# A change to a kernel

A Trainium2 kernel in raw Bass. Each change is traced through the code before it is run; then its result is given, and at the end why.

## The inputs

The reference program's inputs, by name, type and shape:

~~~text
L0_attn_hidden_states: float32 [8, 1024, 128]
L0_attn_norm_w: float32 [128]
L0_attn_norm_b: float32 [128]
L0_attn_in_proj_w: float32 [512, 128]
L0_attn_conv_w: float32 [256, 1, 4]
L0_attn_conv_b: float32 [256]
L0_attn_x_proj_w: float32 [96, 256]
L0_attn_dt_proj_w: float32 [256, 64]
L0_attn_dt_proj_b: float32 [256]
L0_attn_A_log: float32 [256, 16]
L0_attn_D: float32 [256]
L0_attn_out_proj_w: float32 [128, 256]
L0_ffn_mix_kernel: float32 [3, 128]
L0_ffn_W1: float32 [9, 128, 32]
L0_ffn_b1: float32 [9, 32]
L0_ffn_W2: float32 [9, 32, 128]
L0_ffn_b2: float32 [9, 128]
L0_ffn_Wo1: float32 [128, 32]
L0_ffn_bo1: float32 [32]
L0_ffn_Wo2: float32 [32, 9]
L0_ffn_bo2: float32 [9]
L0_ffn_gamma: float32 [128]
L0_ffn_beta: float32 [128]
~~~

## The kernel

This version passes the check below. Parts that the changes do not touch are left out, as marked.

~~~python
import numpy as np
import concourse.bass as bass
from concourse import mybir
from contextlib import ExitStack
f32 = mybir.dt.float32
bf16 = mybir.dt.bfloat16
ALU = mybir.AluOpType
ACT = mybir.ActivationFunctionType
AX = mybir.AxisListType
BATCH, SEQ, DM = 8, 1024, 128
DI, DS, DC, DR = 256, 16, 4, 64
PATHS, PW = 9, 32
P = 128
TILES = SEQ // P
HALF = SEQ // 2
TQ = HALF // P
BLK = DI // P
DG, DW = DI // 32, 32
NG = DS // 4
UNITS = 2 * DG
XR = 4
# ... lines 22 to 28 stand in the diff
class Steps:
    def __init__(self, eng, sem, total):
        self.eng, self.sem, self.total, self.k, self.g = eng, sem, total, 0, 0
    def begin(self, g):
        self.g, self.k = g, 0
    def did(self, ins):
        self.k += 1
        ins.then_inc(self.sem, 1)
    def wait(self):
        need(self.eng, self.sem, self.g * self.total + self.k)
    def end(self):
        assert self.k == self.total, (self.k, self.total)
def build(nc, x_in, wxz_in, convw_in, convb_in, normw_in, normb_in, xpw_in, dtw_in, dtb_in, alog_in, dpar_in,
# ... lines 42 to 46 left out
    with ExitStack() as ctx:
        def sb(name, shape, dt=f32):
            return ctx.enter_context(nc.sbuf_tensor(name, shape, dt))
        def ps(name, shape, dt=f32):
            return ctx.enter_context(nc.psum_tensor(name, shape, dt))
        def sem(name):
            return ctx.enter_context(nc.semaphore(name))
        wxz = sb("wxz", [P, 2 * DI])
# ... lines 55 to 60 left out
        dtb = sb("dtb", [P, BLK])
        a_neg = sb("a_neg", [P, DG * NG])
        dpar = sb("dpar", [P, BLK])
        wo = sb("wo", [P, BLK, DM])
        mix = sb("mix", [P, 3])
        w1 = sb("w1", [P, PATHS * PW + PW])
        b1 = sb("b1", [P, 3])
        w2 = sb("w2", [P, 3, DM])
        wo2 = sb("wo2", [P, PATHS])
        bo2 = sb("bo2", [P, PATHS])
        gamma = sb("gamma", [P, DM])
        beta = sb("beta", [P, DM])
        ident = sb("ident", [P, P])
        selrep = sb("selrep", [P, 4, P])
        sel32 = sb("sel32", [P, 4, DW])
        seld = sb("seld", [P, BLK, 4, DW])
        ssum = sb("ssum", [P, DW])
        pathsel = sb("pathsel", [PATHS, 3, P], bf16)
        desc = sb("desc", [P, PATHS])
        xt = sb("xt", [P, TILES, DM])
        ht = sb("ht", [P, SEQ])
        xpad = sb("xpad", [P, DC - 1 + SEQ])
        sp_ln = sb("sp_ln", [P, SEQ])
        sp_t = sb("sp_t", [P, SEQ])
        xd = sb("xd", [DR + 2 * DS, SEQ])
        dtv = [sb(f"dtv{q}", [P, BLK, SEQ]) for q in range(2)]
        duv = [sb(f"duv{q}", [P, BLK, SEQ]) for q in range(2)]
        u = [sb(f"u{q}", [P, BLK, SEQ]) for q in range(2)]
        zs = sb("zs", [P, 2, DG, P])
        b_rep = [sb(f"b_rep{h}", [P, NG, HALF]) for h in range(2)]
        c_rep = [sb(f"c_rep{h}", [P, NG, HALF]) for h in range(2)]
        decay = sb("decay", [P, 2, NG, HALF])
        st = sb("st", [P, XR, NG, HALF])
        h_last = sb("h_last", [P, DG, NG])
        g = sb("g", [P, DG, P])
        g_blk = sb("g_blk", [P, BLK, TQ, P])
        s = sb("s", [P, TILES, DM])
        x1 = sb("x1", [P, TILES, DM])
        x1t = sb("x1t", [P, SEQ + 2])
        xm = sb("xm", [P, SEQ])
        hid = sb("hid", [P, 3, HALF])
        pathsel32 = xm[0:PATHS, 0:3 * P]
        oh_t = sb("oh_t", [PATHS, HALF], bf16)
        bn = [sb(f"bn{k}", [P, TILES, 6]) for k in range(2)]
# ... lines 105 to 115 stand in the diff
        x_loaded = sem("x_loaded")
        ln0_var = sem("ln0_var")
        ln0_log = sem("ln0_log")
        ln0_rough = sem("ln0_rough")
        ln0_done = sem("ln0_done")
        a_full = sem("a_full")
        a_free = sem("a_free")
        conv_done = sem("conv_done")
        u_ready = sem("u_ready")
# ... lines 125 to 131 stand in the diff
        c_loaded = [sem(f"c_loaded{h}") for h in range(2)]
        pre_step = sem("pre_step")
        post_step = sem("post_step")
        dt_rep_full = sem("dt_rep_full")
        du_rep_full = sem("du_rep_full")
        decay_done = sem("decay_done")
# ... lines 138 to 141 left out
        ysum_done = sem("ysum_done")
        gate_done = sem("gate_done")
# ... lines 144 to 150 stand in the diff
        ln1_done = sem("ln1_done")
# ... lines 152 to 158 stand in the diff
        LOADS = [(wxz, wxz_in), (convw, convw_in), (convb, convb_in), (normw, normw_in), (normb, normb_in),
                 (xpw, xpw_in), (dtw, dtw_in), (dtb, dtb_in), (a_neg, alog_in), (dpar, dpar_in), (wo, wo_in),
                 (mix, mix_in), (w1, w1_in), (b1, b1_in), (w2, w2_in), (wo2, wo2_in), (bo2, bo2_in),
                 (gamma, gamma_in), (beta, beta_in), (ident, ident_in), (selrep, selrep_in), (sel32, sel32_in),
                 (ssum, ssum_in), (desc, desc_in)]
        LOADED = 16 * (len(LOADS) + 1)
# ... lines 165 to 174 left out
        def _(sp):
            def reached(sem, count):
                need(sp, sem, count)
            def load_bc(counts, q, h, loaded_by):
                for which, rep, sem_, used in ((0, b_rep, b_loaded, dbu_done), (1, c_rep, c_loaded, cmul_done)):
                    reached(used, counts[loaded_by])
                    for n in range(4):
                        rows = bc_dram[q, which].rearrange("(g n) t -> n g t", n=4)[n, :, h * HALF:(h + 1) * HALF]
                        sp.dma_start(rep[h][32 * n:32 * n + 32, :, :],
                                     rows.unsqueeze(0).broadcast_to([32, NG, HALF])).then_inc(sem_[h], 16)
            def reshuffle(gates, projected):
                reached(gate_done, gates)
                reached(b_full, projected)
                for tq in range(TQ):
                    for j in range(4):
                        sp.dma_start(g_blk[32 * j:32 * j + 32, :, tq, :],
                                     g[32 * tq:32 * tq + 32, :, :].rearrange("d (c j) t -> d j c t", j=4)[:, j]
                                     ).then_inc(g_moved, 16)
            for dst, src in LOADS:
                full = tuple(slice(None) for _ in dst.shape)
                sp.dma_start(dst[full], src).then_inc(w_loaded, 16)
            sp.dma_start(pathsel32, pathsel_in).then_inc(w_loaded, 16)
            def body(b, q, main, pre, post):
                counts = dict(transposed=NA * b + 2, half_read=UNITS * b, gates_before=4 * b, projected_0=NB * b - NB + 1,
                              xd_ready=NA * (b + 1) + 8, rows_read=64 * b, rows_stored=32 * (b + 2),
                              half_read_next=UNITS * b + DG, gates_0=4 * b + 2, projected_1=NB * b - NB + 2,
                              out_before=b, stored=16 * b)
                if not isinstance(b, int):
                    counts = {k: sp.to_reg(c) for k, c in counts.items()}
                for v in range(UNITS):
# ... lines 205 to 215 stand in the diff
                        for which in range(2):
                            sp.dma_start(bc_dram[1 - q, which], xd[DR + DS * which:DR + DS * which + DS, :]
                                         ).then_inc(bc_stored, 16)
                        reached(bc_stored, counts["rows_stored"])
# ... lines 220 to 229 stand in the diff
            sp.wait_ge(out_stored, 16 * BATCH)
            sp.wait_ge(bc_stored, 32 * BATCH)
        @block.tensor
        def _(pe):
            pe.wait_ge(w_loaded, LOADED)
            pe.wait_ge(tables_ready, 2)
            mm = nc.tensor.matmul
# ... lines 237 to 251 stand in the diff
                   start=True, stop=True).then_inc(du_rep_full, 1)
            def sum_states(b, q, v):
                h, dg = v // DG, v % DG
                k, col = dg // 4, (dg % 4) * P
                pe.wait_ge(cmul_done, UNITS * b + v + 1)
                if dg % 4 == 0:
                    need(pe, gate_done, 4 * b + 2 * h + k - 1)
                for n in range(NG + 1):
                    for tq in range(TQ):
                        o = y_bank[k][32 * tq:32 * tq + 32, col:col + P]
                        if n == 0:
                            t0 = h * HALF + tq * P
                            last = mm(o, seld[:, k, dg % 4, :], u[q][:, k, t0:t0 + P], start=True, stop=False)
                        else:
                            last = mm(o, ssum[:, :], st[:, v % XR, n - 1, tq * P:(tq + 1) * P],
                                      start=False, stop=n == NG)
                last.then_inc(ysum_done, 1)
# ... lines 269 to 295 stand in the diff
                            job_a(c, h)
                            for t in range(TQ):
# ... lines 298 to 310 stand in the diff
                            for k in range(BLK):
# ... lines 312 to 375 stand in the diff
            act.wait_ge(w_loaded, LOADED)
            nc.scalar.activation(a_neg[:, :], a_neg[:, :], ACT.Exp).then_inc(a_exp, 1)
            act.wait_ge(tables_ready, 2)
            def rough_rsqrt(g_, buf, var, log, rough):
                act.wait_ge(var, g_ + 1)
# ... lines 381 to 479 stand in the diff
                        pool.wait_ge(scan_done, NG * w + NG)
                        if h == 0:
                            pool.wait_ge(h_saved, DG * b + dg + 1)
                        if dg == 0:
# ... lines 484 to 493 stand in the diff
            pool.wait_ge(w_loaded, LOADED)
            program(pool, body)
        @block.vector
        def _(dve):
            tt, ts, stt = nc.vector.tensor_tensor, nc.vector.tensor_scalar, nc.vector.scalar_tensor_tensor
            before = Steps(dve, pre_step, PRE_STEPS)
            after = Steps(dve, post_step, POST_STEPS)
            nc.vector.memset(xpad[:, 0:DC - 1], 0.0)
            nc.vector.memset(x1t[:, 0:1], 0.0)
            nc.vector.memset(x1t[:, SEQ + 1:SEQ + 2], 0.0)
            nc.vector.memset(hid[:, 2, :], 0.0).then_inc(tables_ready, 1)
            dve.wait_ge(w_loaded, LOADED)
            dve.wait_ge(a_exp, 1)
            ts(a_neg[:, :], a_neg[:, :], -1.0, None, ALU.mult)
            nc.vector.tensor_copy(pathsel[:, :, :], pathsel32.rearrange("p (k n) -> p k n", k=3))
            for k in range(BLK):
                last = ts(seld[:, k, :, :], sel32[:, :, :], dpar[:, k:k + 1], None, ALU.mult)
            last.then_inc(tables_ready, 1)
            dve.wait_ge(tables_ready, 2)
            def statistics(steps, buf, src):
                mean, diff, var2, _, veps = sm[buf][0:5]
                for t in range(TILES):
                    last = nc.vector.bn_stats(bn[buf][:, t, :], src[:, t, :])
                steps.did(last)
                steps.wait()
# ... lines 519 to 521 left out
                steps.wait()
# ... lines 523 to 525 left out
                steps.wait()
                return tt(veps[:, :], diff[:, :], var2[:, :], ALU.add)
            def refine(steps, buf):
                _, q_, _, _, veps, _, r0, r = sm[buf]
                steps.did(tt(q_[:, :], r0[:, :], r0[:, :], ALU.mult))
                steps.wait()
                steps.did(tt(q_[:, :], q_[:, :], veps[:, :], ALU.mult))
                steps.wait()
                steps.did(ts(q_[:, :], q_[:, :], -0.5, 1.5, ALU.mult, ALU.add))
                steps.wait()
                steps.did(tt(r[:, :], r0[:, :], q_[:, :], ALU.mult))
                steps.wait()
            def normalise(buf, dst, src):
                mean, r = sm[buf][0], sm[buf][7]
                for t in range(TILES):
                    last = ts(dst[:, t, :], src[:, t, :], mean[:, t:t + 1], r[:, t:t + 1], ALU.subtract, ALU.mult)
                return last
            def body(b, q, main, pre, post):
                c = b + 1
                for v in range(UNITS):
                    if main:
                        h, dg, w, r = v // DG, v % DG, UNITS * b + v, v % XR
                        dve.wait_ge(du_rep_full, w + 1)
                        need(dve, ysum_done, w - XR + 1)
                        if dg == 0:
# ... lines 551 to 556 stand in the diff
                        for n in range(NG):
                            dve.wait_ge(decay_done, NG * w + n + 1)
                            nc.vector.tensor_tensor_scan(st[:, r, n, :], decay[:, v % 2, n, :], st[:, r, n, :],
                                                         h_last[:, dg, n:n + 1] if h else 0.0,
                                                         ALU.mult, ALU.add).then_inc(scan_done, 1)
                        if h == 0:
                            dve.wait_ge(scan_done, NG * w + NG)
                            nc.vector.tensor_copy(h_last[:, dg, :], st[:, r, :, HALF - 1]).then_inc(h_saved, 1)
                    gates = {6: (b, 0, 0), 10: (b, 0, 1), 14: (b, 1, 0), 2: (b - 1, 1, 1)}
                    if v in gates and (post if v == 2 else main):
                        o, gh, k = gates[v]
                        dve.wait_ge(ysum_done, UNITS * o + DG * gh + 4 * k + 4)
                        dve.wait_ge(a_free, NA * o + 16)
# ... lines 570 to 586 stand in the diff
                        for i in (1, 2):
                            before.wait()
# ... lines 589 to 610 stand in the diff
                        h = 0 if v == 15 else 1
                        if h == 0:
# ... lines 613 to 643 stand in the diff
                                     ALU.is_equal))
                        after.wait()
                        after.did(tt(sc[1][:, :, :], sc[1][:, :, :], desc[:, :].unsqueeze(1).broadcast_to(wide),
                                     ALU.mult))
                        after.wait()
                        after.did(nc.vector.tensor_reduce(scm[1][:, :], sc[1][:, :, :], AX.X, ALU.max))
# ... lines 650 to 674 stand in the diff
                        after.wait()
                        after.did(tt(s[:, :, :], s[:, :, :], gamma[:, :].unsqueeze(1).broadcast_to([P, TILES, DM]),
                                     ALU.mult))
                        after.wait()
                        dve.wait_ge(x1b_ready, b)
# ... lines 680 to 685 stand in the diff
                        after.end()
            program(dve, body)
def kernel(**inputs):
# ... lines 689 to 693 left out
    F = _np.float32
    def blocks(v):
        return v.reshape((2, 128) + v.shape[1:]).swapaxes(0, 1)
    w1 = _np.zeros((128, 320), F)
    w1[:, 0:288] = A["ffn_W1"].transpose(1, 0, 2).reshape(128, 288)
    w1[:, 288:320] = A["ffn_Wo1"]
    b1 = _np.zeros((384,), F)
    b1[0:288] = A["ffn_b1"].reshape(288)
    b1[288:320] = A["ffn_bo1"]
    w2 = _np.zeros((384, 128), F)
    w2[0:288] = A["ffn_W2"].reshape(288, 128)
    w2[288:297] = A["ffn_b2"]
    wo2 = _np.zeros((128, 9), F)
# ... lines 707 to 709 left out
    selrep = _np.zeros((128, 4, 4, 32), F)
    sel32 = _np.zeros((128, 4, 32), F)
    ssum = _np.zeros((4, 32, 32), F)
    pathsel = _np.zeros((9, 384), F)
# ... lines 714 to 758 left out
~~~

## The check

Each version is built for the chip and then run in the instruction-level simulator with its race detector on. The run must end, and the outputs must be finite and agree with the reference within bounds. A version can fail by a data race, a semaphore race, a deadlock, NaN or inf, wrong values, a read of memory that it has not written, or a refusal by the build. The simulator fills memory that was never written with NaN and refuses most reads of bytes that still belong to an earlier tile. The race detector takes semaphore waits and drains, with what follows from them, as order. Queue order serves between TensorE's matmuls and transposes, except in the row-tile case below; on another engine it does not order a compute instruction's write after an earlier compute instruction's read, whatever the distance. It also counts as data races, when nothing orders them, two engines on one PSUM bank and 32-partition quadrant, reads included; two matmuls from different row tiles of one tiling mode into one bank and quadrant; and two Pool instructions in which different Q7 cores both read or both write the same 16 partitions, the cores being counted from each operand's start partition. A wait on an engine's compute instruction covers its earlier compute instructions. Most reads of SBUF or PSUM bytes last written under another tensor's name are refused, padding included.

## Change 1, to the kernel above

~~~diff
--- before.py
+++ after.py
@@ -22,7 +22,7 @@
 EPS = 1e-5
 NA = 16
 NB = 22
-PRE_STEPS, POST_STEPS = 17, 34
+PRE_STEPS, POST_STEPS = 13, 34
 def need(eng, sem, count):
     if not isinstance(count, int) or count > 0:
         eng.wait_ge(sem, count)
@@ -105,11 +105,11 @@
         sm = [[sb(f"sm{k}_{i}", [P, TILES]) for i in range(8)] for k in range(2)]
         sc = [sb(f"sc{i}", [P, TQ, PATHS]) for i in range(3)]
         scm = [sb(f"scm{i}", [P, TQ]) for i in range(2)]
-        dt_bank = [ps(f"dt_bank{i}", [P, HALF]) for i in range(2)]
+        dt_bank = ps("dt_bank", [P, HALF])
         du_bank = [ps(f"du_bank{i}", [P, HALF]) for i in range(2)]
         y_bank = [ps(f"y_bank{i}", [P, 4 * P]) for i in range(2)]
         bank_a = ps("bank_a", [P, 512])
-        bank_b = ps("bank_b", [P, 512])
+        banks_b = [ps(f"bank_b{i}", [P, 512]) for i in range(2)]
         w_loaded = sem("w_loaded")
         tables_ready = sem("tables_ready")
         a_exp = sem("a_exp")
@@ -125,7 +125,10 @@
         sp_abs = sem("sp_abs")
         sp_exp = sem("sp_exp")
         sp_log = sem("sp_log")
-        sp_used = sem("sp_used")
+        sp_round = sem("sp_round")
+        sp_small = sem("sp_small")
+        sp_big = sem("sp_big")
+        sp_sum = sem("sp_sum")
         dt_ready = sem("dt_ready")
         bc_stored = sem("bc_stored")
         b_loaded = [sem(f"b_loaded{h}") for h in range(2)]
@@ -144,7 +147,7 @@
         g_moved = sem("g_moved")
         xr_loaded = sem("xr_loaded")
         b_full = sem("b_full")
-        b_free = sem("b_free")
+        b_free = [sem(f"b_free{i}") for i in range(2)]
         ln_var = [None] + [sem(f"ln{k}_var") for k in (1, 2, 3)]
         ln_log = [None] + [sem(f"ln{k}_log") for k in (1, 2, 3)]
         ln_rough = [None] + [sem(f"ln{k}_rough") for k in (1, 2, 3)]
@@ -152,7 +155,6 @@
         xmix_done = sem("xmix_done")
         oh_ready = sem("oh_ready")
         oh_copied = sem("oh_copied")
-        s2_done = sem("s2_done")
         x1b_ready = sem("x1b_ready")
         out_ready = sem("out_ready")
         out_stored = sem("out_stored")
@@ -205,11 +207,11 @@
                     if v == 0 and pre:
                         reached(a_full, counts["transposed"])
                         sp.dma_start(xt[:, :, :], x_tok[b + 1]).then_inc(x_loaded, 16)
+                    if v == 3 and post:
+                        reshuffle(counts["gates_before"], counts["projected_0"])
                     if v == 3 and main:
                         load_bc(counts, q, 1, "half_read")
-                    if v == 3 and post:
-                        reshuffle(counts["gates_before"], counts["projected_0"])
-                    if v == 10 and pre:
+                    if v == 9 and pre:
                         reached(a_free, counts["xd_ready"])
                         reached(b_loaded[1], counts["rows_read"])
                         reached(c_loaded[1], counts["rows_read"])
@@ -220,10 +222,10 @@
                         load_bc(counts, 1 - q, 0, "half_read_next")
                     if v == 11 and main:
                         reshuffle(counts["gates_0"], counts["projected_1"])
-                    if v == 14 and post:
+                    if v == 13 and post:
                         reached(out_ready, counts["out_before"])
                         sp.dma_start(out_tok[b - 1], s[:, :, :]).then_inc(out_stored, 16)
-                    if v == 14 and main:
+                    if v == 13 and main:
                         reached(out_stored, counts["stored"])
                         sp.dma_start(s[:, :, :], x_tok[b]).then_inc(xr_loaded, 16)
             program(sp, body)
@@ -237,15 +239,16 @@
             def job_a(b, k):
                 need(pe, a_free, NA * b + k)
             def job_b(b, k):
-                need(pe, b_free, NB * b + k)
+                need(pe, b_free[k % 2], NB // 2 * b + k // 2)
+                return banks_b[k % 2]
             def replicate(b, q, v):
                 h, dg = v // DG, v % DG
                 w = UNITS * b + v
                 cols = slice(h * HALF, (h + 1) * HALF)
                 if v == 0:
                     pe.wait_ge(dt_ready, 2 * (b + 1))
-                need(pe, decay_done, NG * (w - 1))
-                mm(dt_bank[v % 2][:, :], selrep[:, dg % 4, :], dtv[q][:, dg // 4, cols],
+                need(pe, decay_done, NG * w)
+                mm(dt_bank[:, :], selrep[:, dg % 4, :], dtv[q][:, dg // 4, cols],
                    start=True, stop=True).then_inc(dt_rep_full, 1)
                 need(pe, dbu_done, w - 1)
                 mm(du_bank[v % 2][:, :], selrep[:, dg % 4, :], duv[q][:, dg // 4, cols],
@@ -269,27 +272,22 @@
             def body(b, q, main, pre, post):
                 c = b + 1
                 for v in range(UNITS):
-                    if v < UNITS - 2 and main:
-                        replicate(b, q, v + 2)
-                    if v >= UNITS - 2 and pre:
-                        replicate(c, 1 - q, v + 2 - UNITS)
                     if v >= 2 and main:
                         sum_states(b, q, v - 2)
                     if v < 2 and post:
                         sum_states(b - 1, 1 - q, v + UNITS - 2)
-                    if v in (2, 3) and main:
-                        for k in range(2):
-                            h = v - 2
-                            job_a(b, 12 + 2 * h + k)
-                            if h == 0 and k == 0:
-                                need(pe, a_free, NA * b + 2)
-                            for j in range(4):
-                                for tq in range(TQ):
-                                    d0 = DI + (4 * k + j) * DW
-                                    t0 = h * HALF + tq * P
-                                    last = mm(bank_a[32 * tq:32 * tq + 32, j * P:(j + 1) * P], wxz[:, d0:d0 + DW],
-                                              ht[:, t0:t0 + P], start=True, stop=True)
-                            last.then_inc(a_full, 1)
+                    if v == 2 and main:
+                        need(pe, a_free, NA * b + 2)
+                        for h in range(2):
+                            for k in range(2):
+                                job_a(b, 12 + 2 * h + k)
+                                for j in range(4):
+                                    for tq in range(TQ):
+                                        d0 = DI + (4 * k + j) * DW
+                                        t0 = h * HALF + tq * P
+                                        last = mm(bank_a[32 * tq:32 * tq + 32, j * P:(j + 1) * P],
+                                                  wxz[:, d0:d0 + DW], ht[:, t0:t0 + P], start=True, stop=True)
+                                last.then_inc(a_full, 1)
                     if v == 4 and pre:
                         pe.wait_ge(ln0_done, c + 1)
                         for h in range(2):
@@ -298,13 +296,13 @@
                                 last = nc.tensor.transpose(bank_a[:, t * P:(t + 1) * P], xt[:, TQ * h + t, :],
                                                            ident[:, :])
                             last.then_inc(a_full, 1)
-                    if v in (5, 7) and pre:
-                        k = (v - 5) // 2
+                    if v in (5, 6) and pre:
+                        k = v - 5
                         for h in range(2):
                             job_a(c, 2 + 2 * k + h)
                             mm(bank_a[:, :], wxz[:, k * P:(k + 1) * P], ht[:, h * HALF:(h + 1) * HALF],
                                start=True, stop=True).then_inc(a_full, 1)
-                    if v == 9 and pre:
+                    if v == 8 and pre:
                         pe.wait_ge(u_ready, 2 * (c + 1))
                         for h in range(2):
                             job_a(c, 6 + h)
@@ -312,64 +310,70 @@
                                 last = mm(bank_a[0:DR + 2 * DS, :], xpw[:, k, :],
                                           u[1 - q][:, k, h * HALF:(h + 1) * HALF], start=k == 0, stop=k == BLK - 1)
                             last.then_inc(a_full, 1)
-                    if v in (10, 11) and pre:
-                        k = v - 10
+                    if v in (9, 10) and pre:
+                        k = v - 9
                         for h in range(2):
                             job_a(c, 8 + 2 * k + h)
                             mm(bank_a[:, :], dtw[:, k * P:(k + 1) * P], xd[:, h * HALF:(h + 1) * HALF],
                                start=True, stop=True).then_inc(a_full, 1)
                     o = b if v == 15 else b - 1
-                    if (v == 15 and main) or (v == 4 and post):
+                    if (v == 15 and main) or (v == 3 and post):
                         h = 0 if v == 15 else 1
-                        job_b(o, h)
+                        bank = job_b(o, h)
                         pe.wait_ge(g_moved, 256 * (2 * o + h + 1))
                         for tq in range(TQ):
                             for k in range(BLK):
-                                last = mm(bank_b[:, tq * DM:(tq + 1) * DM], g_blk[:, k, tq, :], wo[:, k, :],
+                                last = mm(bank[:, tq * DM:(tq + 1) * DM], g_blk[:, k, tq, :], wo[:, k, :],
                                           start=k == 0, stop=k == BLK - 1)
                         last.then_inc(b_full, 1)
-                    if v == 6 and post:
+                    if v == 5 and post:
                         pe.wait_ge(ln1_done, b)
                         for h in range(2):
-                            job_b(b - 1, 2 + h)
+                            bank = job_b(b - 1, 2 + h)
                             for t in range(TQ):
-                                last = nc.tensor.transpose(bank_b[:, t * P:(t + 1) * P], x1[:, TQ * h + t, :],
+                                last = nc.tensor.transpose(bank[:, t * P:(t + 1) * P], x1[:, TQ * h + t, :],
                                                            ident[:, :])
                             last.then_inc(b_full, 1)
-                    if v in (8, 11) and post:
-                        h = 0 if v == 8 else 1
+                    if v in (9, 11) and post:
+                        k8 = 4 + 9 * (0 if v == 9 else 1) + 8
+                        bank = job_b(b - 1, k8)
+                        pe.wait_ge(b_free[(k8 - 1) % 2], NB // 2 * (b - 1) + (k8 - 1) // 2 + 1)
+                        for t in range(TQ):
+                            for k in range(3):
+                                last = mm(bank[:, t * DM:(t + 1) * DM], hid[:, k, t * P:(t + 1) * P], w2[:, k, :],
+                                          start=k == 0, stop=k == 2)
+                        last.then_inc(b_full, 1)
+                    if v in (7, 9) and post:
+                        h = 0 if v == 7 else 1
                         base = 4 + 9 * h
-                        cols = slice(h * HALF, (h + 1) * HALF)
                         pe.wait_ge(xmix_done, b)
                         for k in range(3):
                             m = P if k < 2 else 2 * PW
-                            job_b(b - 1, base + k)
-                            mm(bank_b[0:m, :], w1[:, k * P:k * P + m], xm[:, cols],
+                            bank = job_b(b - 1, base + k)
+                            mm(bank[0:m, :], w1[:, k * P:k * P + m], xm[:, h * HALF:(h + 1) * HALF],
                                start=True, stop=True).then_inc(b_full, 1)
-                        job_b(b - 1, base + 3)
+                        bank = job_b(b - 1, base + 3)
+                        pe.wait_ge(b_free[base % 2], NB // 2 * (b - 1) + (base + 2) // 2 + 1)
                         for t in range(TQ):
-                            last = mm(bank_b[:, t * PATHS:(t + 1) * PATHS], hid[:, 2, t * P:(t + 1) * P], wo2[:, :],
+                            last = mm(bank[:, t * PATHS:(t + 1) * PATHS], hid[:, 2, t * P:(t + 1) * P], wo2[:, :],
                                       start=True, stop=True)
                         last.then_inc(b_full, 1)
-                    if v in (9, 12) and post:
-                        h = 0 if v == 9 else 1
+                    if v in (8, 10) and post:
+                        h = 0 if v == 8 else 1
                         base = 4 + 9 * h
-                        job_b(b - 1, base + 4)
+                        bank = job_b(b - 1, base + 4)
                         pe.wait_ge(oh_ready, 2 * (b - 1) + h + 1)
                         for t in range(TQ):
-                            last = nc.tensor.transpose(bank_b[0:PATHS, t * P:(t + 1) * P], sc[2][:, t, :], ident[:, :])
+                            last = nc.tensor.transpose(bank[0:PATHS, t * P:(t + 1) * P], sc[2][:, t, :], ident[:, :])
                         last.then_inc(b_full, 1)
+                        pe.wait_ge(oh_copied, 2 * (b - 1) + h + 1)
                         for k in range(3):
-                            job_b(b - 1, base + 5 + k)
-                            mm(bank_b[:, :], pathsel[:, k, :], oh_t[:, :], start=True, stop=True).then_inc(b_full, 1)
-                    if v in (10, 13) and post:
-                        h = 0 if v == 10 else 1
-                        job_b(b - 1, 4 + 9 * h + 8)
-                        for t in range(TQ):
-                            for k in range(3):
-                                last = mm(bank_b[:, t * DM:(t + 1) * DM], hid[:, k, t * P:(t + 1) * P], w2[:, k, :],
-                                          start=k == 0, stop=k == 2)
-                        last.then_inc(b_full, 1)
+                            bank = job_b(b - 1, base + 5 + k)
+                            mm(bank[:, :], pathsel[:, k, :], oh_t[:, :], start=True, stop=True).then_inc(b_full, 1)
+                    if v < UNITS - 2 and main:
+                        replicate(b, q, v + 2)
+                    if v >= UNITS - 2 and pre:
+                        replicate(c, 1 - q, v + 2 - UNITS)
             program(pe, body)
         @block.scalar
         def _(act):
@@ -381,99 +385,115 @@
                 nc.scalar.activation(sm[buf][5][:, :], sm[buf][4][:, :], ACT.Ln).then_inc(log, 1)
                 act.wait_ge(log, g_ + 1)
                 nc.scalar.activation(sm[buf][6][:, :], sm[buf][5][:, :], ACT.Exp, scale=-0.5).then_inc(rough, 1)
+            def exp_and_log_tables():
+                nc.scalar.preload_act_table_set("natural_log_exp_and_others")
             def decays(b, v):
                 w = UNITS * b + v
                 act.wait_ge(dt_rep_full, w + 1)
                 need(act, scan_done, NG * (w - 1))
                 for n in range(NG):
                     k = (v % DG) * NG + n
-                    nc.scalar.activation(decay[:, v % 2, n, :], dt_bank[v % 2][:, :], ACT.Exp,
+                    nc.scalar.activation(decay[:, v % 2, n, :], dt_bank[:, :], ACT.Exp,
                                          scale=a_neg[:, k:k + 1]).then_inc(decay_done, 1)
             def body(b, q, main, pre, post):
                 c = b + 1
+                exp_and_log_tables()
                 for v in range(UNITS):
                     if v < UNITS - 1 and main:
                         decays(b, v + 1)
                     if v == UNITS - 1 and pre:
                         decays(c, 0)
-                    if v in (2, 3) and main:
-                        h = v - 2
-                        for k in range(2):
-                            act.wait_ge(a_full, NA * b + 12 + 2 * h + k + 1)
-                            need(act, gate_done, 4 * b)
-                            nc.scalar.activation(zs[:, h, 4 * k:4 * k + 4, :],
+                    if v == 1 and pre:
+                        rough_rsqrt(c, 0, ln0_var, ln0_log, ln0_rough)
+                    if v == 2 and main:
+                        need(act, gate_done, 4 * b)
+                        for j in range(4):
+                            act.wait_ge(a_full, NA * b + 12 + j + 1)
+                            nc.scalar.activation(zs[:, j // 2, 4 * (j % 2):4 * (j % 2) + 4, :],
                                                  bank_a[:, :].rearrange("p (j t) -> p j t", j=4), ACT.Silu
                                                  ).then_inc(a_free, 1)
-                    if v == 3 and pre:
-                        rough_rsqrt(c, 0, ln0_var, ln0_log, ln0_rough)
+                        exp_and_log_tables()
                     if v == 4 and pre:
                         for h in range(2):
                             act.wait_ge(a_full, NA * c + h + 1)
                             nc.scalar.activation(ht[:, h * HALF:(h + 1) * HALF], bank_a[:, :], ACT.Identity,
                                                  scale=normw[:, 0:1], bias=normb[:, 0:1]).then_inc(a_free, 1)
-                    if v in (5, 7) and pre:
-                        k = (v - 5) // 2
+                    if v in (5, 6) and pre:
+                        k = v - 5
                         need(act, conv_done, 2 * c + k)
                         for h in range(2):
                             act.wait_ge(a_full, NA * c + 2 + 2 * k + h + 1)
                             nc.scalar.activation(xpad[:, DC - 1 + h * HALF:DC - 1 + (h + 1) * HALF], bank_a[:, :],
                                                  ACT.Copy).then_inc(a_free, 1)
-                    if v == 9 and pre:
+                    if v == 7 and pre:
                         for k in range(BLK):
                             act.wait_ge(conv_done, 2 * c + k + 1)
                             nc.scalar.activation(u[1 - q][:, k, :], u[1 - q][:, k, :], ACT.Silu).then_inc(u_ready, 1)
-                    if v == 9 and pre:
+                    if v == 8 and pre:
                         need(act, bc_stored, 32 * (b + 1))
                         for h in range(2):
                             act.wait_ge(a_full, NA * c + 6 + h + 1)
                             nc.scalar.activation(xd[:, h * HALF:(h + 1) * HALF], bank_a[0:DR + 2 * DS, :], ACT.Copy
                                                  ).then_inc(a_free, 1)
-                    if v in (10, 11) and pre:
-                        k = v - 10
+                    if v in (9, 10) and pre:
+                        k = v - 9
                         for h in range(2):
                             cols = slice(h * HALF, (h + 1) * HALF)
                             act.wait_ge(a_full, NA * c + 8 + 2 * k + h + 1)
-                            nc.scalar.activation(duv[1 - q][:, k, cols], bank_a[:, :], ACT.Abs,
-                                                 bias=dtb[:, k:k + 1]).then_inc(sp_abs, 1)
+                            nc.scalar.activation(duv[1 - q][:, k, cols], bank_a[:, :], ACT.Abs, bias=dtb[:, k:k + 1]
+                                                 ).then_inc(sp_abs, 1)
                             nc.scalar.activation(dtv[1 - q][:, k, cols], bank_a[:, :], ACT.Relu,
                                                  bias=dtb[:, k:k + 1]).then_inc(a_free, 1)
+                        y = duv[1 - q][:, k, :]
                         act.wait_ge(sp_abs, 4 * c + 2 * k + 2)
-                        nc.scalar.activation(duv[1 - q][:, k, :], duv[1 - q][:, k, :], ACT.Exp, scale=-1.0
-                                             ).then_inc(sp_exp, 1)
+                        nc.scalar.activation(y, y, ACT.Exp, scale=-1.0).then_inc(sp_exp, 1)
+                        nc.scalar.preload_act_table_set("natural_log")
                         act.wait_ge(sp_exp, 2 * c + k + 1)
-                        need(act, sp_used, 2 * c + k)
-                        nc.scalar.activation(sp_ln[:, :], duv[1 - q][:, k, :], ACT.Ln, bias=1.0).then_inc(sp_log, 1)
+                        need(act, sp_big, 2 * c + k)
+                        nc.scalar.activation(sp_ln[:, :], y, ACT.Ln, bias=1.0).then_inc(sp_log, 1)
+                        need(act, sp_small, 2 * c + k)
+                        nc.scalar.activation(sp_t[:, :], y, ACT.Identity, bias=1.0).then_inc(sp_round, 1)
+                        exp_and_log_tables()
+                    if v == 4 and post:
+                        rough_rsqrt(b - 1, 1, ln_var[1], ln_log[1], ln_rough[1])
                     if v == 5 and post:
-                        rough_rsqrt(b - 1, 1, ln_var[1], ln_log[1], ln_rough[1])
-                    if v == 6 and post:
                         for h in range(2):
                             act.wait_ge(b_full, NB * (b - 1) + 2 + h + 1)
-                            nc.scalar.activation(x1t[:, 1 + h * HALF:1 + (h + 1) * HALF], bank_b[:, :], ACT.Copy
-                                                 ).then_inc(b_free, 1)
-                    if v in (8, 11) and post:
-                        base = NB * (b - 1) + (4 if v == 8 else 13)
+                            nc.scalar.activation(x1t[:, 1 + h * HALF:1 + (h + 1) * HALF], banks_b[h][:, :], ACT.Copy
+                                                 ).then_inc(b_free[h], 1)
+                    if v in (7, 9) and post:
+                        h = 0 if v == 7 else 1
+                        base = 4 + 9 * h
                         for k in range(3):
-                            act.wait_ge(b_full, base + k + 1)
+                            act.wait_ge(b_full, NB * (b - 1) + base + k + 1)
+                            bank, free = banks_b[(base + k) % 2], b_free[(base + k) % 2]
                             if k < 2:
-                                nc.scalar.activation(hid[:, k, :], bank_b[:, :], ACT.Identity, bias=b1[:, k:k + 1]
-                                                     ).then_inc(b_free, 1)
+                                nc.scalar.activation(hid[:, k, :], bank[:, :], ACT.Identity, bias=b1[:, k:k + 1]
+                                                     ).then_inc(free, 1)
                             else:
-                                nc.scalar.activation(hid[0:PW, k, :], bank_b[0:PW, :], ACT.Identity,
+                                nc.scalar.activation(hid[0:PW, k, :], bank[0:PW, :], ACT.Identity,
                                                      bias=b1[0:PW, k:k + 1])
-                                nc.scalar.activation(hid[PW:2 * PW, k, :], bank_b[PW:2 * PW, :], ACT.Tanh,
-                                                     bias=b1[PW:2 * PW, k:k + 1]).then_inc(b_free, 1)
-                    if v in (9, 12) and post:
-                        base = NB * (b - 1) + (4 if v == 9 else 13)
-                        act.wait_ge(b_full, base + 5)
-                        nc.scalar.activation(oh_t[:, :], bank_b[0:PATHS, :], ACT.Copy).then_inc(oh_copied, 1)
-                        nc.scalar.activation(hid[PW:PW + PATHS, 2, :], bank_b[0:PATHS, :], ACT.Copy).then_inc(b_free, 1)
-                    if v == 14 and post:
+                                nc.scalar.activation(hid[PW:2 * PW, k, :], bank[PW:2 * PW, :], ACT.Tanh,
+                                                     bias=b1[PW:2 * PW, k:k + 1]).then_inc(free, 1)
+                        exp_and_log_tables()
+                    if v == 7 and pre and not post:
+                        exp_and_log_tables()
+                    if v in (8, 10) and post:
+                        h = 0 if v == 8 else 1
+                        k = 4 + 9 * h + 4
+                        act.wait_ge(b_full, NB * (b - 1) + k + 1)
+                        nc.scalar.activation(oh_t[:, :], banks_b[k % 2][0:PATHS, :], ACT.Copy).then_inc(oh_copied, 1)
+                        nc.scalar.activation(hid[PW:PW + PATHS, 2, :], banks_b[k % 2][0:PATHS, :], ACT.Copy
+                                             ).then_inc(b_free[k % 2], 1)
+                    if v == 11 and post:
                         rough_rsqrt(b - 1, 1, ln_var[2], ln_log[2], ln_rough[2])
+                    if v == 12 and post:
                         rough_rsqrt(b - 1, 1, ln_var[3], ln_log[3], ln_rough[3])
             program(act, body)
         @block.gpsimd
         def _(pool):
             def body(b, q, main, pre, post):
+                c = b + 1
                 for v in range(UNITS):
                     if main:
                         h, dg, w = v // DG, v % DG, UNITS * b + v
@@ -484,10 +504,19 @@
                             pool.wait_ge(c_loaded[h], 64 * (b + 1))
                         nc.gpsimd.tensor_tensor(st[:, v % XR, :, :], st[:, v % XR, :, :], c_rep[h][:, :, :], ALU.mult
                                                 ).then_inc(cmul_done, 1)
-                    if v == 13 and post:
-                        if not main:
-                            pool.wait_ge(w_loaded, LOADED)
-                        pool.wait_ge(s2_done, b)
+                    if v in (9, 10) and pre:
+                        k = v - 9
+                        dtk = dtv[1 - q][:, k, :]
+                        pool.wait_ge(a_free, NA * c + 10 + 2 * k)
+                        pool.wait_ge(sp_log, 2 * c + k + 1)
+                        nc.gpsimd.tensor_tensor(dtk, dtk, sp_ln[:, :], ALU.add).then_inc(sp_big, 1)
+                    if v in (10, 11) and pre:
+                        k = v - 10
+                        pool.wait_ge(sp_sum, 2 * c + k + 1)
+                        nc.gpsimd.tensor_tensor(duv[1 - q][:, k, :], dtv[1 - q][:, k, :], u[1 - q][:, k, :], ALU.mult
+                                                ).then_inc(dt_ready, 1)
+                    if v == 11 and post:
+                        pool.wait_ge(b_free[1], NB // 2 * b)
                         nc.gpsimd.tensor_tensor(x1[:, :, :], x1[:, :, :],
                                                 beta[:, :].unsqueeze(1).broadcast_to([P, TILES, DM]), ALU.add
                                                 ).then_inc(x1b_ready, 1)
@@ -551,6 +580,15 @@
                             dve.wait_ge(b_loaded[h], 64 * (b + 1))
                         tt(st[:, r, :, :], du_bank[v % 2][:, :].unsqueeze(1).broadcast_to([P, NG, HALF]),
                            b_rep[h][:, :, :], ALU.mult).then_inc(dbu_done, 1)
+                    if v in (9, 11) and post:
+                        hh = 0 if v == 9 else 1
+                        for k in range(3):
+                            m = P if k < 2 else PW
+                            j = 4 + 9 * hh + 5 + k
+                            dve.wait_ge(b_full, NB * (b - 1) + j + 1)
+                            tt(hid[0:m, k, :], hid[0:m, k, :], banks_b[j % 2][0:m, :], ALU.mult
+                               ).then_inc(b_free[j % 2], 1)
+                    if main:
                         dve.wait_ge(dbu_done, w + 1)
                         if h == 1:
                             dve.wait_ge(h_saved, DG * b + dg + 1)
@@ -570,17 +608,17 @@
                         need(dve, g_moved, 256 * (2 * o + gh))
                         tt(g[:, 4 * k:4 * k + 4, :], y_bank[k][:, :].rearrange("p (j t) -> p j t", j=4),
                            zs[:, gh, 4 * k:4 * k + 4, :], ALU.mult).then_inc(gate_done, 1)
-                    if v == 2 and pre:
+                    if v == 0 and pre:
                         before.begin(c)
                         dve.wait_ge(x_loaded, 16 * (c + 1))
                         statistics(before, 0, xt).then_inc(ln0_var, 1)
-                    if v == 3 and pre:
+                    if v == 2 and pre:
                         dve.wait_ge(ln0_var, c + 1)
                         dve.wait_ge(ln0_rough, c + 1)
                         refine(before, 0)
                         normalise(0, xt, xt).then_inc(ln0_done, 1)
-                    if v in (6, 8) and pre:
-                        k = (v - 6) // 2
+                    if v in (6, 7) and pre:
+                        k = v - 6
                         dve.wait_ge(a_free, NA * c + 4 + 2 * k)
                         dst = u[1 - q][:, k, :]
                         before.did(ts(dst, xpad[:, 0:SEQ], convw[:, k, 0:1], convb[:, k:k + 1], ALU.mult, ALU.add))
@@ -589,22 +627,15 @@
                             before.did(stt(dst, xpad[:, i:i + SEQ], convw[:, k, i:i + 1], dst, ALU.mult, ALU.add))
                         before.wait()
                         stt(dst, xpad[:, 3:3 + SEQ], convw[:, k, 3:4], dst, ALU.mult, ALU.add).then_inc(conv_done, 1)
-                    if v in (11, 12) and pre:
-                        k = v - 11
-                        y = duv[1 - q][:, k, :]
-                        dtk = dtv[1 - q][:, k, :]
-                        dve.wait_ge(sp_exp, 2 * c + k + 1)
-                        ts(sp_t[:, :], y, 1.0, 1.0, ALU.add, ALU.subtract)
-                        dve.wait_ge(sp_log, 2 * c + k + 1)
-                        before.did(tt(dtk, dtk, sp_ln[:, :], ALU.add))
-                        before.wait()
-                        before.did(tt(y, y, sp_t[:, :], ALU.subtract))
-                        before.wait()
-                        tt(dtk, dtk, y, ALU.add).then_inc(sp_used, 1)
-                        dve.wait_ge(sp_used, 2 * c + k + 1)
-                        tt(y, dtk, u[1 - q][:, k, :], ALU.mult).then_inc(dt_ready, 1)
-                    if v == 12 and pre:
-                        dve.wait_ge(dt_ready, 2 * (c + 1))
+                    if v in (10, 11) and pre:
+                        k = v - 10
+                        y, dtk, n = duv[1 - q][:, k, :], dtv[1 - q][:, k, :], 2 * c + k + 1
+                        dve.wait_ge(sp_round, n)
+                        stt(y, sp_t[:, :], 1.0, y, ALU.subtract, ALU.subtract).then_inc(sp_small, 1)
+                        dve.wait_ge(sp_small, n)
+                        dve.wait_ge(sp_big, n)
+                        tt(dtk, dtk, y, ALU.subtract).then_inc(sp_sum, 1)
+                    if v == 11 and pre:
                         before.end()
                     o = b if v == 15 else b - 1
                     if (v == 15 and main) or (v == 4 and post):
@@ -613,31 +644,40 @@
                             dve.wait_ge(xr_loaded, 16 * (o + 1))
                         dve.wait_ge(b_full, NB * o + h + 1)
                         sh = s[:, TQ * h:TQ * h + TQ, :]
-                        stt(sh, sh, 2.0, bank_b[:, :].rearrange("p (t m) -> p t m", t=TQ), ALU.mult, ALU.add
-                            ).then_inc(b_free, 1)
+                        stt(sh, sh, 2.0, banks_b[h][:, :].rearrange("p (t m) -> p t m", t=TQ), ALU.mult, ALU.add
+                            ).then_inc(b_free[h], 1)
                     if v == 4 and post:
                         after.begin(b - 1)
-                        dve.wait_ge(b_free, NB * (b - 1) + 2)
+                        dve.wait_ge(b_free[1], NB // 2 * (b - 1) + 1)
                         statistics(after, 1, s).then_inc(ln_var[1], 1)
                     if v == 5 and post:
                         dve.wait_ge(ln_rough[1], b)
                         refine(after, 1)
                         normalise(1, x1, s).then_inc(ln1_done, 1)
-                    if v == 7 and post:
-                        dve.wait_ge(b_free, NB * (b - 1) + 4)
+                    if v == 6 and post:
+                        for h in range(2):
+                            dve.wait_ge(b_free[h], NB // 2 * (b - 1) + 2)
                         after.did(ts(xm[:, :], x1t[:, 0:SEQ], mix[:, 0:1], None, ALU.mult))
                         after.wait()
                         after.did(stt(xm[:, :], x1t[:, 1:1 + SEQ], mix[:, 1:2], xm[:, :], ALU.mult, ALU.add))
                         after.wait()
                         stt(xm[:, :], x1t[:, 2:2 + SEQ], mix[:, 2:3], xm[:, :], ALU.mult, ALU.add).then_inc(xmix_done, 1)
-                    if v in (8, 11) and post:
-                        base = NB * (b - 1) + (4 if v == 8 else 13)
+                    if v in (9, 11) and post:
+                        hh = 0 if v == 9 else 1
+                        k = 4 + 9 * hh + 8
+                        dve.wait_ge(b_full, NB * (b - 1) + k + 1)
+                        tt(s[:, TQ * hh:TQ * hh + TQ, :], x1[:, TQ * hh:TQ * hh + TQ, :],
+                           banks_b[k % 2][:, :].rearrange("p (t m) -> p t m", t=TQ), ALU.add
+                           ).then_inc(b_free[k % 2], 1)
+                    if v in (8, 10) and post:
                         hh = 0 if v == 8 else 1
+                        base = 4 + 9 * hh
+                        k = base + 3
                         wide = [P, TQ, PATHS]
-                        dve.wait_ge(b_full, base + 4)
-                        tt(sc[0][:, :, :], bank_b[:, 0:TQ * PATHS].rearrange("p (t n) -> p t n", t=TQ),
-                           bo2[:, :].unsqueeze(1).broadcast_to(wide), ALU.add).then_inc(b_free, 1)
-                        dve.wait_ge(b_free, base + 4)
+                        dve.wait_ge(b_full, NB * (b - 1) + k + 1)
+                        tt(sc[0][:, :, :], banks_b[k % 2][:, 0:TQ * PATHS].rearrange("p (t n) -> p t n", t=TQ),
+                           bo2[:, :].unsqueeze(1).broadcast_to(wide), ALU.add).then_inc(b_free[k % 2], 1)
+                        dve.wait_ge(b_free[k % 2], NB // 2 * (b - 1) + k // 2 + 1)
                         after.did(nc.vector.tensor_reduce(scm[0][:, :], sc[0][:, :, :], AX.X, ALU.max))
                         after.wait()
                         after.did(tt(sc[1][:, :, :], sc[0][:, :, :], scm[0][:, :].unsqueeze(2).broadcast_to(wide),
@@ -650,25 +690,11 @@
                         after.wait()
                         tt(sc[2][:, :, :], sc[1][:, :, :], scm[1][:, :].unsqueeze(2).broadcast_to(wide),
                            ALU.is_equal).then_inc(oh_ready, 1)
-                    if v in (9, 12) and post:
-                        base = NB * (b - 1) + (4 if v == 9 else 13)
-                        for k in range(3):
-                            m = P if k < 2 else PW
-                            dve.wait_ge(b_full, base + 5 + k + 1)
-                            tt(hid[0:m, k, :], hid[0:m, k, :], bank_b[0:m, :], ALU.mult).then_inc(b_free, 1)
-                    if v in (10, 13) and post:
-                        hh = 0 if v == 10 else 1
-                        base = NB * (b - 1) + (4 if v == 10 else 13)
-                        dve.wait_ge(b_full, base + 9)
-                        i = tt(s[:, TQ * hh:TQ * hh + TQ, :], x1[:, TQ * hh:TQ * hh + TQ, :],
-                               bank_b[:, :].rearrange("p (t m) -> p t m", t=TQ), ALU.add)
-                        i.then_inc(b_free, 1)
-                    if v == 13 and post:
-                        dve.wait_ge(b_free, NB * b)
+                    if v == 11 and post:
+                        for i in range(2):
+                            dve.wait_ge(b_free[i], NB // 2 * b)
                         statistics(after, 1, s).then_inc(ln_var[2], 1)
-                        dve.wait_ge(ln_var[2], b)
-                        nc.vector.memset(sm[1][3][:, 0:1], 0.0).then_inc(s2_done, 1)
-                    if v == 14 and post:
+                    if v == 12 and post:
                         dve.wait_ge(ln_rough[2], b)
                         refine(after, 1)
                         after.did(normalise(1, s, s))
@@ -680,6 +706,7 @@
                         after.did(tt(s[:, :, :], s[:, :, :], x1[:, :, :], ALU.add))
                         after.wait()
                         statistics(after, 1, s).then_inc(ln_var[3], 1)
+                    if v == 13 and post:
                         dve.wait_ge(ln_rough[3], b)
                         refine(after, 1)
                         normalise(1, s, s).then_inc(out_ready, 1)
~~~

### Trace

1. Hunks in order.
- PRE_STEPS 17 to 13.
- PSUM: `dt_bank` two to one, `bank_b` becomes `banks_b[2]`.
- Semaphores: `sp_used` out; `sp_round`, `sp_small`, `sp_big`, `sp_sum` in; `b_free` is a pair; `s2_done` out.
- SP: reshuffle before `load_bc` at v=3; stores at 9, s traffic at 13.
- PE: per-parity `job_b`, `decay_done` count `NG * w`, `replicate` last, z jobs together at v=2, jobs on other units.
- ACT: table preloads, moved blocks, `sp_t` written here.
- Pool: `dtv` add, `duv` product, x1+beta at 11.
- DVE: hid products between dbu and scans, shorter softplus, moved LN and FFN blocks.

2. PSUM space. 1+2+2+1+2 = 8 banks of 2 KiB, the full eight. No SBUF tensor grows.

3. Step counts. `refine` has 4 `did`s and each conv 3, one softplus 2. Old: S+4+6+4 = 17 gives S=3; new 3+4+6 = 13. No `after.did` is added or dropped, so 34 stands.

4. Single `dt_bank`: can PE overwrite it under ACT? Unit w waits `need(pe, decay_done, NG * w)`, all four reads of every earlier unit. Unit 0 skips, unit 1 waits 4, unit 16 waits 64. Does this cycle? ACT at v runs decays(v+1), whose `replicate` is at the end of PE v-1. It also wants scans through v-1. PE v then issues unit v+2 after decays(v+1). At the seam, v=14 replicates c's unit 0 after decays(15), which ACT runs at v=14; ACT runs decays(c,0) at 15. It advances.

5. `b_free` pair. Job k waits `b_free[k%2] >= 11*b + k//2`. PE order: v=15: 0; 3: 1; 5: 2,3; 7: 4-7; 8: 8-11; 9: 12, then 13-16; 10: 17-20; 11: 21. That is 22, eleven per parity. ACT and DVE both increment each semaphore; can increments swap? Job k+2 on a bank starts only after k is released, so each parity is serial. Job 7 waits additionally on parity 0 for 11(b-1)+4, which is job 6's hid write. Job 16 waits parity 1 for 8, job 15. Job 12 waits parity 1 for 6, job 11; job 21 waits parity 0 for 11, job 20. All match.

6. Cycle at v=8 and 9. PE v=8 issues job 11 only after DVE frees job 9, and that product is in DVE v=9, before `replicate(10)`. DVE v=9 before it needs `du_rep_full` for unit 9 (PE v=7) and `ysum_done` for unit 5 (PE v=7). Both are earlier. Its scans come afterwards, with decays(9) from ACT v=8, whose dt matmul is PE v=7. PE v=9 needs job 12 freed for job 14; DVE v=9 does that after its scans, without PE v=9's end. Units 10 and 11 repeat this: job 20 waits for job 18's product in DVE v=11, which needs unit 11 from PE v=9 and sum 7 from PE v=9. Closed.

7. hid and `oh_t`. PE now waits `oh_copied` explicitly, since job 9 is on the other bank. ACT's overwrite of hid for h=1 waits job 13's `b_full`, after job 12's matmuls in PE. The second `oh_t` write waits job 17, after jobs 9-11. DVE's product on hid rows 0:32 of block 2 and ACT's copy into rows 32:41 are different partitions. The wo2 matmul of job 7 precedes job 8, whose `b_full` gates that copy.

8. z jobs at v=2. Four jobs share `bank_a`, each waiting for the previous Silu. ACT waits `gate_done` 4b, the DVE gate at v=2, which needs sum 15 of b-1 from PE v=1. No loop back to PE v=2. Slices `j // 2`, `4 * (j % 2)` follow PE's h,k order. ht is overwritten at v=4 after `a_full` of later transposes.

9. Softplus, k=0. ACT: Abs, `sp_abs` 4c+2, Exp in place, `sp_exp`, Ln into `sp_ln`, Identity into `sp_t`. Pool waits `a_free` 16c+10 (Relu done) and `sp_log`, adds into dtv, `sp_big`. DVE waits `sp_round`, which covers ACT's earlier Ln read, and writes y = (sp_t-1)-e. It then waits `sp_small` and `sp_big` and subtracts y, `sp_sum`. The old code added e-((1+e)-1), so the sign agrees. Pool waits `sp_sum` and writes duv = dtv*u; DVE's reads of y precede that. u was finished by ACT before `sp_log`. `dt_ready` reaches 2(c+1) at v=11, before PE v=14.

10. Buffer reuse for k=1. `sp_ln` waits `sp_big` 2c+1 and `sp_t` waits `sp_small` 2c+1. ACT v=10 thus needs DVE v=10, whose scans need decays(10) from ACT v=9. Pool v=10 does k=1's add before k=0's product; its `sp_log` needs only Pool v=9's `sp_big` and DVE v=10's `sp_small`. DVE v=11 then waits Pool v=10. No cycle. duv's old PE readers lie before the `a_full` that ACT waits for.

11. Legality. Pool's new operands are all SBUF, float32, partitions 0-127, so each Q7 core stays on its own 16 partitions. The Trainium skill bars Pool from PSUM; nothing here touches it. The new `stt` and the ACT forms have operands in SBUF or PSUM at start partitions 0 or 32.

12. Removed `s2_done`. Pool now waits `b_free[1] >= 11*b`; the last odd job is 21, freed by DVE's add that reads x1, and earlier reads are covered. DVE's statistics wait both parities. DVE v=12 waits `x1b_ready` before the final add, and Pool v=11 depends on nothing later than DVE v=11.

13. Earlier-moved blocks. LN0: statistics v=0, ACT v=1, refine v=2, transpose v=4. Conv at 6 and 7 follows xpad at 5 and 6, with `conv_done` 2c+1 guarding the second xpad; Silu at ACT v=7, xd at 8. xm at DVE v=6 waits both parities at +2, jobs 2 and 3. LN1: job 1 at PE v=3, DVE 4, ACT 4, DVE 5, PE 5. LN2 and LN3: DVE 11, ACT 11, DVE 12, ACT 12, DVE 13.

14. SP. Reshuffle at v=3 waits `gate_done` 4b (DVE v=2) and job 0; 16 DMAs give the 256 that PE v=3 awaits. The loads behind it precede unit 8. The v=9 store wants `a_free` 16c+8 (ACT v=8). At v=13, out waits DVE v=13, and `out_stored` precedes the reload of s that DVE v=15 awaits.

15. Tables. The Trainium skill names `natural_log_exp_and_others`; it does not list a set "natural_log". It says a load is normally placed before each activation that needs one. The builder's treatment of this call is not shown and remains the residual risk.

16. Weighing. No fault was found. The riskiest new access is Pool's write of duv over y after DVE's in-place use; `pool.wait_ge(sp_sum, 2 * c + k + 1)` closes it. The densest wait chain, v=8 to 11, unwinds. The forecast is that the version passes, with the preload names and the left-out lines as the remaining doubt.

Verdict before the run: it passes the check (chance of passing: 83 in 100).

### Result

The version passed the check.

## Why change 1 passed

A near version failed with a data race:

~~~text
RaceCondition: Single-core race (core 0)
READ(hid) without proper synchronization with prior op WRITE(hid) which is DVE instruction #317, but this READ is only synchronized with DVE instructions through #316.
Prior Instruction I-5686 : DVE TensorTensor wait:S[b_full]>=R[DVE_tmp_5683] out=[dt.float32@hid_set+1024:[[1536, 32], [1, 512]]] in=[dt.float32@hid_set+1024:[[1536, 32], [1, 512]], dt.float32@bank_b1_set:[[512, 32], [1, 512]]] op=AluOpType.mult  update:S[b_free1]++1
[cut]
~~~

From that version to this one (the hunks that bear on the fault; 5 others are left out):

~~~diff
--- before.py
+++ after.py
@@ -336,5 +336,7 @@
                             last.then_inc(b_full, 1)
                     if v in (9, 11) and post:
-                        bank = job_b(b - 1, 4 + 9 * (0 if v == 9 else 1) + 8)
+                        k8 = 4 + 9 * (0 if v == 9 else 1) + 8
+                        bank = job_b(b - 1, k8)
+                        pe.wait_ge(b_free[(k8 - 1) % 2], NB // 2 * (b - 1) + (k8 - 1) // 2 + 1)
                         for t in range(TQ):
                             for k in range(3):
~~~

The change could most easily have broken at the last FFN projection. With one `bank_b`, `need(pe, b_free, NB * b + k)` made job 12 wait until job 11's product, the final write of `hid`, had released the bank. With two banks, `job_b` for job 12 waits on `b_free[0]` alone, at 11(b-1)+6, which ends with job 10. Job 11's product releases `b_free[1]`. The added line `pe.wait_ge(b_free[(k8 - 1) % 2], NB // 2 * (b - 1) + (k8 - 1) // 2 + 1)` waits for `b_free[1]` at 11(b-1)+6, since jobs 1, 3, 5, 7, 9 and 11 are six. For job 21 it waits for `b_free[0]` at 11(b-1)+11, through job 20.

The near version lacks that line. Its message names DVE #317, a product into `hid_set+1024` (block k=2, 32 partitions) from `bank_b1` that updates `b_free1`. That is job 11. The unordered read is likely job 12's matmul, covered only through #316, likely job 10's product. The rule, that a read needs a wait covering another engine's write, comes from the message and the check. A skill page agrees that engines synchronise only through semaphores.

The trace in hindsight. The forecast was right. Step 5 decided it: "Job 12 waits parity 1 for 6, job 11; job 21 waits parity 0 for 11, job 20" recounts correctly and is the very wait the near version lacks.

Step 10 is false where it says "its `sp_log` needs only Pool v=9's `sp_big` and DVE v=10's `sp_small`". The Ln that increments `sp_log` waits for `sp_big` but stands before `need(act, sp_small, 2 * c + k)`, so for k=1 it does not need DVE v=10's `sp_small`. That wait holds back the Identity into `sp_t`. The conclusion of no cycle stands.

Step 15 left the preload's treatment open; the pass settles that the build and simulator accept it, not the chip. Step 3's S=3 rests partly on left-out lines.

To carry over. When one PSUM bank with one release count becomes two with separate counts, list what else the single count ordered, such as SBUF operands written by the job before, and check that each consumer still has a wait that covers the write, such as one on the other bank's count.
